# A change to a kernel

A Trainium2 kernel in raw Bass. Each change is traced through the code before it is run; then its result is given, and at the end why.

## The inputs

From the reference program:

~~~python
kernel_name = 'mk_decoder_postln_d2_seqx_r4_89a94b'
~~~

The reference program's inputs, by name, type and shape:

~~~text
x: float32 [8, 256, 512]
ctx_2048: float32 [8, 256, 512]
L0_attn_w_qkv: float32 [1536, 512]
L0_attn_w_out: float32 [512, 512]
L0_xattn_Wq: float32 [512, 512]
L0_xattn_bq: float32 [512]
L0_xattn_Wkv: float32 [512, 1024]
L0_xattn_bkv: float32 [1024]
L0_xattn_Wp: float32 [512, 512]
L0_xattn_bp: float32 [512]
L0_ffn_W0: float32 [2048, 512]
L0_ffn_bias0: float32 [2048]
L0_ffn_W1: float32 [512, 2048]
L0_ffn_bias1: float32 [512]
L1_attn_W_in: float32 [512, 1024]
L1_attn_conv_w: float32 [512, 512, 4]
L1_attn_conv_b: float32 [512]
L1_attn_W_x: float32 [512, 160]
L1_attn_W_dt: float32 [128, 512]
L1_attn_b_dt: float32 [512]
L1_attn_A_log: float32 [512, 16]
L1_attn_D: float32 [512]
L1_attn_W_out: float32 [512, 512]
L1_xattn_Wq: float32 [512, 512]
L1_xattn_Wg: float32 [512, 512]
L1_xattn_bg: float32 [512]
L1_xattn_Wkv: float32 [1024, 512]
L1_xattn_Wo: float32 [512, 512]
L1_ffn_gate: float32 [8, 512]
L1_ffn_expert_bias: float32 [8]
L1_ffn_w1: float32 [8, 256, 512]
L1_ffn_w2: float32 [8, 512, 256]
L1_ffn_w3: float32 [8, 256, 512]
L1_ffn_shared_w1: float32 [256, 512]
L1_ffn_shared_w2: float32 [512, 256]
L1_ffn_shared_w3: float32 [256, 512]
~~~

## The kernel

This version passes the check below. Parts that the changes do not touch are left out, as marked.

~~~python
from contextlib import ExitStack
import concourse.bass as bass
from concourse import mybir
F32 = mybir.dt.float32
F16 = mybir.dt.float16
BF16 = mybir.dt.bfloat16
I16 = mybir.dt.int16
ALU = mybir.AluOpType
ACT = mybir.ActivationFunctionType
AX = mybir.AxisListType
P = 128
B, S, D = 8, 256, 512
T = B * S
TT = T // P
TB = S // P
KD = D // P
H, HD = 16, 32
HQ = P // HD
EPS = 1e-5
SCALE = 1.0 / float(HD) ** 0.5
# ... lines 21 to 23 left out
ONE = 1
class Chain:
    def __init__(self, eng, sem, per=0, turn=0):
        self.eng, self.sem, self.per, self.turn, self.n = eng, sem, per, turn, 0
    def __call__(self, ins):
        self.n += 1
        ins.then_inc(self.sem, 1)
        self.eng.wait_ge(self.sem, ONE + self.turn * self.per + self.n)
    def end(self):
        assert self.n == self.per, (self.n, self.per)
def normalise(v, chain, y, out, ln, n):
    for t in range(TB):
        ins = v.bn_stats(ln.stats[:, t, :], y[:, t, :])
    chain(ins)
    v.sem_inc(ln.stats_seen, 1)
    for t in range(TB):
        ins = v.bn_aggr(ln.moments[:, t, :], ln.stats[:, t, :])
    chain(ins)
    v.tensor_scalar(ln.shifted[:, :], ln.moments[:, :, 1], EPS, None, ALU.add).then_inc(ln.shifted_ready, 1)
    v.wait_ge(ln.rstd_ready, ONE + n + 1)
    for t in range(TB):
        ins = v.tensor_scalar(out[:, t, :], y[:, t, :], ln.moments[:, t, 0:1], ln.rstd[:, t:t + 1],
                              ALU.subtract, ALU.mult)
    return ins
def inverse_root(g, ln, n):
    g.wait_ge(ln.shifted_ready, ONE + n + 1)
    g.tensor_tensor(ln.rstd[:, :], ln.shifted[:, :], ln.minus_half[:, :], ALU.pow).then_inc(ln.rstd_ready, 1)
# ... lines 51 to 61 left out
def flat(a):
    return a.rearrange("p a b -> p (a b)")
def spread(row, n):
    return row.rearrange("p (o d) -> p o d", o=1).to_broadcast([P, n, row.shape[-1]])
def each(col, n):
    return col.rearrange("p (h o) -> p h o", o=1).to_broadcast([P, col.shape[-1], n])
def transpose_tokens(pe, dst, src, ident):
    for t in range(TB):
        for c in range(KD):
            ins = pe.transpose(dst[:, c, t * P:(t + 1) * P], src[:, t, c * P:(c + 1) * P], ident[:, :])
    return ins
def to_features(pe, dst, w, at, xT, tiles=KD):
    for m in range(tiles):
        for c in range(KD):
            ins = pe.matmul(dst[:, m, :], w[:, c, at + m * P:at + (m + 1) * P], xT[:, c, :],
                            start=(c == 0), stop=(c == KD - 1))
    return ins
def to_tokens(pe, dst, xT, w, at=0, width=D, tiles=KD, first=True, last=True):
    for t in range(TB):
        for c in range(tiles):
            ins = pe.matmul(dst[:, t, :], xT[:, c, t * P:(t + 1) * P], w[:, c, at:at + width],
                            start=(first and c == 0), stop=(last and c == tiles - 1))
    return ins
def as_features(wide):
    return wide[:, :, :].rearrange("p t (a s) -> p (t a) s", s=S)
def inverse_roots(g, ln):
    g.memset(ln.minus_half[:, :], -0.5).then_inc(ln.half_set, 1)
    g.wait_ge(ln.half_set, ONE + 1)
    with g.Fori(0, B) as n:
        inverse_root(g, ln, n)
def stream(sp, load, store):
    load(0, 0)
    with sp.Fori(0, B // 2 - 1) as pair:
        load(pair, 1)
        store(pair, 0)
        load(pair + 1, 0)
        store(pair, 1)
    load(B // 2 - 1, 1)
    store(B // 2 - 1, 0)
    store(B // 2 - 1, 1)
class Phase:
# ... lines 103 to 113 left out
            self.nc.gpsimd.sem_clear(range(nums[0], nums[0] + n))
            nums = nums[n:]
        self.nc.all_engine_barrier()
    def __exit__(self, *a):
        return self.stack.__exit__(*a)
    def sb(self, name, shape, dt=F32):
        return self.stack.enter_context(self.nc.sbuf_tensor(f"{self.name}_{name}", shape, dt))
    def ps(self, name, shape, dt=F32):
        return self.stack.enter_context(self.nc.psum_tensor(f"{self.name}_{name}", shape, dt))
    def sem(self, name, start=ONE):
        self.sems.append(self.stack.enter_context(self.nc.semaphore(f"{self.name}_{name}")))
        if start:
            self.nc.gpsimd.sem_inc(self.sems[-1], start)
        return self.sems[-1]
    def block(self):
        self.nc.all_engine_barrier()
        return self.stack.enter_context(self.nc.Block())
def tokens(dram, b):
    return dram.rearrange("(b t p) d -> p b t d", p=P, t=TB)[:, bass.ds(b, 1), :, :].rearrange("p b t d -> p (b t) d")
def tiled(dram):
    return dram.rearrange("(k p) n -> p k n", p=P)
def over_partitions(dram, n):
    return dram.rearrange("(a n) -> a n", a=1).to_broadcast([P, n])
def self_attention(nc, A, x_in, x_out):
    with Phase(nc, "sa") as p:
        w_qkv = p.sb("w_qkv", [P, KD, 3 * D])
# ... lines 140 to 150 stand in the diff
        top = p.sb("top", [P, HQ, 2])
        neg = [p.sb(f"neg{s}", [P, HQ, 2]) for s in (0, 1)]
        total = p.sb("total", [P, TB, H])
        inv = p.sb("inv", [P, TB, H])
# ... lines 155 to 169 stand in the diff
        v_ps = p.sem("v_ps"); v_sb = p.sem("v_sb")
        sc_ps = p.sem("sc_ps"); sc_read = p.sem("sc_read")
        neg_ready = p.sem("neg_ready"); prob_ready = p.sem("prob_ready")
# ... lines 173 to 357 stand in the diff
                          ALU.add))
    chain(v.tensor_reduce(peak[:, :], heads(raw[:, :, :]), AX.X, ALU.max, apply_absolute_value=True))
    chain(v.tensor_scalar(scale[:, :], peak[:, :], factor / 127.0, 1e-8, ALU.mult, ALU.max))
    chain(v.reciprocal(inverse[:, :], scale[:, :]))
    if factor != 1.0:
        chain(v.tensor_scalar(inverse[:, :], inverse[:, :], factor, None, ALU.mult))
    chain(v.tensor_tensor(heads(raw[:, :, :]), heads(raw[:, :, :]),
                          inverse[:, :].rearrange("p (h o) -> p h o", o=1).to_broadcast([P, TB * H, HD]), ALU.mult))
def cross_projections(nc, A, x_in, keep):
    with Phase(nc, "xp") as p:
        w_q = p.sb("w_q", [P, KD, D])
        w_kv = p.sb("w_kv", [P, KD, 2 * D])
        b_q = p.sb("b_q", [P, D])
        b_k = p.sb("b_k", [P, D])
        b_v = p.sb("b_v", [P, KD])
        x = [p.sb(f"x{s}", [P, TB, D]) for s in (0, 1)]
        cT = [p.sb(f"cT{s}", [P, KD, S]) for s in (0, 1)]
        xT = p.sb("xT", [P, KD, S])
        raw = p.sb("raw", [P, TB, D])
        peak = p.sb("peak", [P, TB * H])
        scale = [p.sb(f"scale{i}", [P, TB * H]) for i in (0, 1)]
        inverse = p.sb("inverse", [P, TB * H])
        k_int = p.sb("k_int", [P, TB, D], BF16)
        k_val = p.sb("k_val", [P, TB, D])
        k_rest = p.sb("k_rest", [P, TB, D])
        k_split = [p.sb(f"k_split{s}", [P, TB, H, 3, HD], BF16) for s in (0, 1)]
# ... lines 384 to 387 left out
        wide = [p.ps(f"wide{s}", [P, TB, D]) for s in range(3)]
        vt_ps = [p.ps(f"vt_ps{s}", [P, TB, D], BF16) for s in (0, 1)]
        consts = p.sem("consts"); w_loaded = p.sem("w_loaded"); kv_loaded = p.sem("kv_loaded")
        x_loaded = [p.sem(f"x_loaded{s}") for s in (0, 1)]
        c_loaded = [p.sem(f"c_loaded{s}") for s in (0, 1)]
        xT_ps = p.sem("xT_ps"); xT_sb = p.sem("xT_sb")
        q_ps = p.sem("q_ps"); q_raw = p.sem("q_raw")
        k_ps = p.sem("k_ps"); k_raw = p.sem("k_raw")
        v_ps = p.sem("v_ps"); v_sb = p.sem("v_sb")
# ... lines 397 to 399 left out
        chain_v = p.sem("chain_v"); chain_g = p.sem("chain_g"); waited = p.sem("waited"); tail = p.sem("tail")
        block = p.block()
        @block.sync
        def _(sp):
            sp.dma_start(keep.ident[:, :], A["ident"]).then_inc(consts, 16)
            sp.dma_start(b_v[:, :], A["L0_xattn_bkv"][D:2 * D].rearrange("(k p) -> p k", p=P),
                         allow_slow_non_contiguous=True).then_inc(consts, 16)
            sp.dma_start(b_q[:, :], over_partitions(A["L0_xattn_bq"], D)).then_inc(consts, 16)
            sp.dma_start(b_k[:, :], over_partitions(A["L0_xattn_bkv"][0:D], D)).then_inc(consts, 16)
            sp.dma_start(w_kv[:, :, :], tiled(A["L0_xattn_Wkv"])).then_inc(kv_loaded, 16)
            sp.dma_start(w_q[:, :, :], tiled(A["L0_xattn_Wq"])).then_inc(w_loaded, 16)
            def load(pair, s):
                n = pair * 2 + s
                sp.wait_ge(xT_ps, ONE + pair * 2)
                sp.dma_start(x[s][:, :, :], tokens(x_in, n)).then_inc(x_loaded[s], 16)
                sp.wait_ge(v_ps, ONE + pair * 2)
                sp.dma_start(cT[s][:, :, :], tiled(A["ctxT"])[:, :, bass.ds(n * S, S)]).then_inc(c_loaded[s], 16)
# ... lines 417 to 421 left out
            stream(sp, load, keep_k)
# ... lines 423 to 425 left out
        def _(pe):
            pe.wait_ge(consts, ONE + 64)
            with pe.Fori(0, B // 2) as pair:
                for s in (0, 1):
                    n = pair * 2 + s
                    pe.wait_ge(x_loaded[s], ONE + pair * 16 + 16)
                    pe.wait_ge(v_sb, ONE + n)
                    for t in range(TB):
                        for c in range(KD):
                            ins = pe.transpose(wide[0][:, :, :].rearrange("p t (a s) -> p (t a) s", s=S)[:, c, t * P:(t + 1) * P],
                                               x[s][:, t, c * P:(c + 1) * P], keep.ident[:, :])
                    ins.then_inc(xT_ps, 1)
# ... lines 438 to 444 left out
                    ins.then_inc(k_ps, 1)
                    pe.wait_ge(xT_sb, ONE + n + 1)
                    pe.wait_ge(w_loaded, ONE + 16)
# ... lines 448 to 452 left out
                    ins.then_inc(q_ps, 1)
# ... lines 454 to 458 left out
                    ins.then_inc(v_ps, 1)
            pe.wait_ge(v_int_ready, ONE + 1)
            for i in range(TT // TB):
                if i >= 2:
                    pe.wait_ge(vt_read, ONE + i - 1)
                for t in range(TB):
                    for m in range(KD):
                        at = (i * TB + t) * P
# ... lines 467 to 470 left out
        def _(act):
            act.wait_ge(consts, ONE + 64)
            act.activation(keep.ident_b[:, :], keep.ident[:, :], ACT.Copy).then_inc(keep.ident_b_ready, 1)
            with act.Fori(0, B) as n:
                act.wait_ge(xT_ps, ONE + n + 1)
                act.wait_ge(q_ps, ONE + n)
                act.activation(xT[:, :, :].rearrange("p k s -> p (k s)"),
                               wide[0][:, :, :].rearrange("p t d -> p (t d)"), ACT.Copy).then_inc(xT_sb, 1)
            for i in range(TT // TB):
                act.wait_ge(vt_ready, ONE + i + 1)
                act.activation(keep.v_int[:, i * TB:(i + 1) * TB, :].rearrange("p t d -> p (t d)"),
                               vt_ps[i % 2][:, :, :].rearrange("p t d -> p (t d)"), ACT.Copy).then_inc(vt_read, 1)
            act.wait_ge(vt_read, ONE + TT // TB)
        @block.vector
        def _(v):
            v.wait_ge(consts, ONE + 64)
            with v.Fori(0, B // 2) as pair:
                for s in (0, 1):
                    n = pair * 2 + s
                    chain = Chain(v, chain_v, 5 + 6 + 1, n)
                    v.wait_ge(k_ps, ONE + n + 1)
# ... lines 492 to 494 left out
                    v.sem_inc(k_raw, 1)
# ... lines 496 to 498 left out
                    v.wait_ge(q_ps, ONE + n + 1)
                    quantise_rows(v, chain, wide[1], b_q[:, :], raw, peak, scale[1], inverse, SCALE)
                    v.sem_inc(q_raw, 1)
# ... lines 502 to 505 left out
                    v.wait_ge(v_ps, ONE + n + 1)
# ... lines 507 to 510 left out
                    ins.then_inc(v_sb, 1)
                    v.wait_ge(v_sb, ONE + n + 1)
                    chain.end()
            end = Chain(v, tail)
# ... lines 515 to 522 left out
        def _(g):
            with g.Fori(0, B // 2) as pair:
                for s in (0, 1):
                    n = pair * 2 + s
                    chain = Chain(g, chain_g, 5, n)
                    part = lambda i: k_split[s][:, :, :, i, :].rearrange("p t h d -> p (t h) d")
# ... lines 529 to 533 left out
                    g.sem_inc(waited, 1)
                    chain(g.tensor_scalar(part(0), heads(k_val), 1.0, None, ALU.mult))
                    chain(g.tensor_tensor(heads(k_rest), heads(k_val), part(0), ALU.subtract))
                    g.sem_inc(waited, 1)
                    chain(g.tensor_scalar(part(1), heads(k_rest), 1.0, None, ALU.mult))
                    chain(g.tensor_tensor(part(2), heads(k_rest), part(1), ALU.subtract))
                    g.sem_inc(k_split_ready, 1)
                    chain.end()
KEYS = 1024
SLOTS = 3
GROUP = 8
GROUPS = TT // GROUP
PREPS = 2 * TT // GROUP
PREP_AT = {2 + 3 * g: g for g in range(PREPS)}
USES = TT * GROUPS + PREPS
class Transposes:
# ... lines 550 to 559 left out
    def copied(self, eng, sems, h, u):
        e = self.by[u % USES]
        eng.wait_ge(sems[e], ONE + h * self.count[e] + sum(self.by[i] == e for i in range(u + 1)))
def cross_heads(nc, keep):
    tr = Transposes()
    with Phase(nc, "xh") as p:
# ... lines 566 to 570 left out
        scale = [p.sb(f"scale{s}", [P, TT]) for s in range(SLOTS)]
        minus = [p.sb(f"minus{s}", [P, TT]) for s in range(SLOTS)]
        prob = [p.sb(f"prob{s}", [P, 2 * KEYS], I16) for s in (0, 1)]
        probT = [p.sb(f"probT{s}", [P, TT, P], BF16) for s in (0, 1)]
        top = p.sb("top", [P, 3])
        low = p.sb("low", [P, 1])
        bias = [p.sb(f"bias{s}", [P, 1]) for s in (0, 1)]
        total = [p.sb(f"total{s}", [P, 2, TT]) for s in range(SLOTS)]
        both = p.sb("both", [P, TT])
        inv = p.sb("inv", [P, TT])
        sc = [p.ps(f"sc{i}", [P, KEYS]) for i in range(SLOTS)]
        tp = p.ps("tp", [P, GROUP * P], BF16)
# ... lines 583 to 587 left out
        rep_ready = p.sem("rep_ready"); head_ready = p.sem("head_ready"); chain_v = p.sem("chain_v"); chain_o = p.sem("chain_o")
# ... lines 589 to 598 left out
        def _(pe):
            def score(s, i):
                t, half = i // 2, i % 2
                for c in range(2):
                    at = half * KEYS + c * D
                    pe.matmul(row(s, i)[:, c * D:(c + 1) * D], qT[s][:, t * P:(t + 1) * P],
                              kT[s][:, at:at + D], start=True, stop=True).then_inc(scores_ready, 1)
# ... lines 606 to 619 left out
            def values(h, s, t, g):
                tr.copied(pe, copied, h, tr.use(t, g))
                for j in range(GROUP):
                    b = g * GROUP + j
                    ins = pe.matmul(o[:, t, :], probT[t % 2][:, b, :], v_head[s][:, b, :],
                                    start=(b == 0), stop=(b == TT - 1))
                if g == GROUPS - 1:
                    ins.then_inc(tile_done, 1)
# ... lines 628 to 665 left out
        def copy_out(eng, tr_out, s, h, t, g):
            u = tr.use(t, g)
            eng.wait_ge(tp_ready, ONE + h * USES + u + 1 + PREPS)
            if t is None:
                dst = (qT if g < PREPS // 2 else kT)[(s + 1) % SLOTS]
                at = (g * GROUP * P) % T
# ... lines 672 to 683 left out
        def _(act):
            copy = lambda out, src: act.activation(out, src, ACT.Copy)
            def exps(h, s, t, half):
                act.activation(prob[t % 2][:, half * KEYS:(half + 1) * KEYS], row(s, 2 * t + half)[:, :],
                               ACT.Exp, bias=bias[t % 2][:, :], scale=scale[s][:, t:t + 1],
                               accum_out=total[s][:, half, t:t + 1]).then_inc(exp_done, 1)
# ... lines 690 to 702 left out
        def _(v):
            copy = lambda out, src: v.tensor_copy(out, src)
            for g in range(PREPS):
                v.wait_ge(tp_ready, ONE + g + 1)
                dst = (qT if g < PREPS // 2 else kT)[0]
                at = (g * GROUP * P) % T
# ... lines 709 to 720 left out
            def maximum(h, s, i):
                scores = row(s, i % (2 * TT))
# ... lines 723 to 787 left out
def cross_output(nc, A, x_in, x_out, keep):
    with Phase(nc, "xo") as p:
# ... lines 790 to 794 left out
        oT = p.sb("oT", [P, KD, S])
        y = p.sb("y", [P, TB, D])
        y_out = [p.sb(f"y_out{s}", [P, TB, D]) for s in (0, 1)]
        ln = Norm(p)
        oT_psum = [p.ps(f"oT_psum{s}", [P, KD, S]) for s in (0, 1)]
        y_psum = [p.ps(f"y_psum{s}", [P, TB, D]) for s in (0, 1)]
        w_loaded = p.sem("w_loaded")
        x_loaded = [p.sem(f"x_loaded{s}") for s in (0, 1)]
        o_loaded = [p.sem(f"o_loaded{s}") for s in (0, 1)]
        stored = [p.sem(f"stored{s}") for s in (0, 1)]
        oT_ps = p.sem("oT_ps"); oT_sb = p.sem("oT_sb"); y_ps = p.sem("y_ps"); y_read = p.sem("y_read")
# ... lines 806 to 808 left out
        def _(sp):
            sp.dma_start(w[:, :, :], tiled(A["L0_xattn_Wp"])).then_inc(w_loaded, 16)
            sp.dma_start(b[:, :], over_partitions(A["L0_xattn_bp"], D)).then_inc(w_loaded, 16)
            def load(pair, s):
                n = pair * 2 + s
                sp.wait_ge(oT_ps, ONE + pair * 2)
                sp.dma_start(o[s][:, :, :].rearrange("p t d -> p (t d)"),
                             keep.o[:, bass.ds(n * TB, TB), :].rearrange("p t d -> p (t d)")).then_inc(o_loaded[s], 16)
                sp.wait_ge(xb_ready, ONE + pair * 2)
                sp.dma_start(x[s][:, :, :], tokens(x_in, n)).then_inc(x_loaded[s], 16)
            def store(pair, s):
                sp.wait_ge(y_done, ONE + pair * 2 + s + 1)
                sp.dma_start(tokens(x_out, pair * 2 + s), y_out[s][:, :, :]).then_inc(stored[s], 16)
# ... lines 822 to 886 left out
        keep.ident = keep.sb("ident", [P, P])
# ... lines 888 to 898 left out
def gelu_ffn(nc, A, x_in, x_out):
# ... lines 900 to 902 left out
    with Phase(nc, "gf") as p:
# ... lines 904 to 909 left out
        ident = p.sb("ident", [P, P])
        x = [p.sb(f"x{s}", [P, TB, D]) for s in (0, 1)]
        xT = p.sb("xT", [P, KD, S], F16)
# ... lines 913 to 915 left out
        y_out = [p.sb(f"y_out{s}", [P, TB, D]) for s in (0, 1)]
        ln = Norm(p)
# ... lines 918 to 921 left out
        consts = p.sem("consts")
        w_loaded = [p.sem(f"w_loaded{i}") for i in (0, 1)]
        top_ready = p.sem("top_ready"); rest_ready = p.sem("rest_ready"); mid_ready = p.sem("mid_ready")
        split = p.sem("split")
        x_loaded = [p.sem(f"x_loaded{s}") for s in (0, 1)]
        x_free = [p.sem(f"x_free{s}") for s in (0, 1)]
        stored = [p.sem(f"stored{s}") for s in (0, 1)]
        xT_ps = p.sem("xT_ps"); xT_sb = p.sem("xT_sb"); hid_ps = p.sem("hid_ps"); hid_sb = p.sem("hid_sb")
        y_ps = p.sem("y_ps"); y_read = p.sem("y_read"); y_done = p.sem("y_done"); chain_v = p.sem("chain_v")
# ... lines 931 to 946 left out
            def load(pair, s):
                sp.wait_ge(x_free[s], ONE + pair)
                sp.dma_start(x[s][:, :, :], tokens(x_in, pair * 2 + s)).then_inc(x_loaded[s], 16)
            def store(pair, s):
                sp.wait_ge(y_done, ONE + pair * 2 + s + 1)
                sp.dma_start(tokens(x_out, pair * 2 + s), y_out[s][:, :, :]).then_inc(stored[s], 16)
# ... lines 953 to 1030 left out
def state_space(nc, A, x_in, x_out):
# ... lines 1032 to 1035 left out
    HALF = N // 2
# ... lines 1037 to 1042 left out
        w_out = p.sb("w_out", [P, KD, D])
        ident = p.sb("ident", [P, P])
# ... lines 1045 to 1049 left out
        xT = [p.sb(f"xT{s}", [P, KD, S]) for s in (0, 1)]
# ... lines 1051 to 1065 left out
        part = [p.sb(f"part{s}", [P, 2, S]) for s in (0, 1)]
        total = p.sb("total", [P, S])
# ... lines 1068 to 1070 left out
        y_out = p.sb("y_out", [P, TB, D])
        ln = Norm(p)
# ... lines 1073 to 1075 left out
        consts = p.sem("consts"); a_ready = p.sem("a_ready"); w_loaded = p.sem("w_loaded")
        conv_loaded = p.sem("conv_loaded"); rest_loaded = p.sem("rest_loaded"); padded = p.sem("padded")
        x_loaded = p.sem("x_loaded"); res_loaded = p.sem("res_loaded"); stored = p.sem("stored")
        xT_ps = p.sem("xT_ps"); xT_sb = p.sem("xT_sb"); xc_ps = p.sem("xc_ps"); xc_sb = p.sem("xc_sb")
# ... lines 1080 to 1087 left out
        chain_y = p.sem("chain_y"); chain_z = p.sem("chain_z")
        block = p.block()
        def steps(eng, step):
            step(-2, 0, False, False, False, True)
            step(-1, 1, False, False, True, True)
            step(0, 0, False, True, True, True)
            with eng.Fori(0, (B - 4) // 2) as pair:
                step(pair * 2 + 1, 1, True, True, True, True)
                step(pair * 2 + 2, 0, True, True, True, True)
            step(B - 3, 1, True, True, True, True)
            step(B - 2, 0, True, True, True, False)
            step(B - 1, 1, True, True, False, False)
            step(B, 0, True, False, False, False)
# ... lines 1101 to 1113 left out
            def step(n, s, has_y, back, has_a, has_b):
                if has_b and not (isinstance(n, int) and n + 3 >= B):
                    sp.wait_ge(xT_ps, ONE + n + 3)
                    sp.dma_start(x[:, :, :], tokens(x_in, n + 3)).then_inc(x_loaded, 16)
                if has_y:
                    sp.wait_ge(y_done, ONE + n - 1)
                    sp.dma_start(y[:, :, :], tokens(x_in, n - 1)).then_inc(res_loaded, 16)
                if has_a:
                    slot = bc_dram[(1 - s):(2 - s), :]
                    sp.wait_ge(dbc_sb, ONE + n + 2)
                    sp.dma_start(slot.rearrange("o (n t) -> (o n) t", t=S), bc[:, :]).then_inc(bc_out, 16)
                if has_y:
                    sp.wait_ge(y_done, ONE + n)
                    sp.dma_start(tokens(x_out, n - 1), y_out[:, :, :]).then_inc(stored, 16)
                if has_a:
                    sp.wait_ge(bc_out, ONE + 16 * (n + 2))
                    sp.wait_ge(drive_ready, ONE + (n + 1) * CHUNKS)
                    sp.dma_start(flat(b_all[:, :, :]), slot[:, 0:N * S].to_broadcast([P, N * S])).then_inc(b_in, 16)
                    sp.wait_ge(weighted, ONE + (n + 1) * CHUNKS)
                    sp.dma_start(flat(c_all[:, :, :]), slot[:, N * S:2 * N * S].to_broadcast([P, N * S])).then_inc(c_in, 16)
# ... lines 1134 to 1377 left out
        ident = p.sb("ident", [P, P])
# ... lines 1379 to 1383 left out
        xT = p.sb("xT", [P, KD, S])
        low = p.sb("low", [P, TB * D])
        k = p.sb("k", [P, TB, D])
        val = p.sb("val", [P, TB, D])
# ... lines 1388 to 1393 left out
        oT = p.sb("oT", [P, KD, S])
        y = p.sb("y", [P, TB, D])
        y_out = [p.sb(f"y_out{s}", [P, TB, D]) for s in (0, 1)]
        ln = Norm(p)
# ... lines 1398 to 1400 left out
        consts = p.sem("consts"); w_loaded = p.sem("w_loaded"); kv_loaded = p.sem("kv_loaded"); ones_set = p.sem("ones_set")
        x_loaded = [p.sem(f"x_loaded{s}") for s in (0, 1)]
        c_loaded = [p.sem(f"c_loaded{s}") for s in (0, 1)]
        x_free = [p.sem(f"x_free{s}") for s in (0, 1)]
        stored = [p.sem(f"stored{s}") for s in (0, 1)]
        xT_ps = p.sem("xT_ps"); xT_sb = p.sem("xT_sb"); k_ps = p.sem("k_ps"); k_sb = p.sem("k_sb")
        v_ps = p.sem("v_ps"); v_sb = p.sem("v_sb"); q_ps = p.sem("q_ps"); q_sb = p.sem("q_sb")
# ... lines 1408 to 1410 left out
        oT_ps = p.sem("oT_ps"); oT_sb = p.sem("oT_sb"); y_ps = p.sem("y_ps"); y_done = p.sem("y_done")
        chain_v = p.sem("chain_v")
# ... lines 1413 to 1422 left out
            def load(pair, s):
                n = pair * 2 + s
                sp.wait_ge(v_ps, ONE + pair * 2)
                sp.dma_start(cT[s][:, :, :], tiled(A["ctxT"])[:, :, bass.ds(n * S, S)]).then_inc(c_loaded[s], 16)
                sp.wait_ge(x_free[s], ONE + pair)
                sp.dma_start(x[s][:, :, :], tokens(x_in, n)).then_inc(x_loaded[s], 16)
            def store(pair, s):
                sp.wait_ge(y_done, ONE + pair * 2 + s + 1)
                sp.dma_start(tokens(x_out, pair * 2 + s), y_out[s][:, :, :]).then_inc(stored[s], 16)
# ... lines 1432 to 1541 left out
def experts(nc, A, x_in, x_out):
    E = 8
# ... lines 1544 to 1553 left out
        bias = p.sb("bias", [P, E])
        order = p.sb("order", [P, E])
        ident = p.sb("ident", [P, P])
        ident_b = p.sb("ident_b", [P, P], BF16)
        x = [p.sb(f"x{s}", [P, TB, D]) for s in (0, 1)]
        xT = p.sb("xT", [P, KD, S])
# ... lines 1560 to 1573 left out
        y_out = [p.sb(f"y_out{s}", [P, TB, D]) for s in (0, 1)]
        ln = Norm(p)
# ... lines 1576 to 1578 left out
        tp = [p.ps(f"tp{i}", [P, KD, S], BF16) for i in (0, 1)]
        consts = p.sem("consts"); ident_ready = p.sem("ident_ready"); s_loaded = p.sem("s_loaded"); e_loaded = p.sem("e_loaded", start=0)
        x_loaded = [p.sem(f"x_loaded{s}") for s in (0, 1)]
        x_free = [p.sem(f"x_free{s}") for s in (0, 1)]
        stored = [p.sem(f"stored{s}") for s in (0, 1)]
        xT_ps = p.sem("xT_ps"); xT_sb = p.sem("xT_sb"); r_ps = p.sem("r_ps"); r_exp = p.sem("r_exp")
        xe_ready = p.sem("xe_ready"); tp_ps = p.sem("tp_ps"); tp_sb = p.sem("tp_sb")
        up_ps = p.sem("up_ps"); act_ready = p.sem("act_ready"); hid_ready = p.sem("hid_ready"); down = p.sem("down")
        y_done = p.sem("y_done"); chain_v = p.sem("chain_v")
# ... lines 1588 to 1597 left out
            def load(pair, s):
                sp.wait_ge(x_free[s], ONE + pair)
                sp.dma_start(x[s][:, :, :], tokens(x_in, pair * 2 + s)).then_inc(x_loaded[s], 16)
            def store(pair, s):
                sp.wait_ge(y_done, ONE + pair * 2 + s + 1)
                sp.dma_start(tokens(x_out, pair * 2 + s), y_out[s][:, :, :]).then_inc(stored[s], 16)
# ... lines 1604 to 1763 left out
    A = {k[3:]: nc.dram_tensor(k, a.shape, mybir.dt.from_np(a.dtype), kind="ExternalInput").ap()
         for k, a in arrays.items()}
# ... lines 1766 to 1769 left out
~~~

## The check

Each version is built for the chip and then run in the instruction-level simulator with its race detector on. The run must end, and the outputs must be finite and agree with the reference within bounds. A version can fail by a data race, a semaphore race, a deadlock, NaN or inf, wrong values, a read of memory that it has not written, or a refusal by the build. The simulator fills memory that was never written with NaN and refuses most reads of bytes that still belong to an earlier tile. The race detector takes semaphore waits and drains, with what follows from them, as order. Queue order serves between TensorE's matmuls and transposes, except in the row-tile case below; on another engine it does not order a compute instruction's write after an earlier compute instruction's read, whatever the distance. It also counts as data races, when nothing orders them, two engines on one PSUM bank and 32-partition quadrant, reads included; two matmuls from different row tiles of one tiling mode into one bank and quadrant; and two Pool instructions in which different Q7 cores both read or both write the same 16 partitions, the cores being counted from each operand's start partition. A wait on an engine's compute instruction covers its earlier compute instructions. Most reads of SBUF or PSUM bytes last written under another tensor's name are refused, padding included.

## Change 1, to the kernel above

~~~diff
--- before.py
+++ after.py
@@ -140,11 +140,11 @@
         w_out = p.sb("w_out", [P, KD, D])
         ident = p.sb("ident", [P, P])
         mask = p.sb("mask", [P, 3, P])
-        x = [p.sb(f"x{s}", [P, TB, D]) for s in (0, 1)]
-        xT = [p.sb(f"xT{s}", [P, KD, S]) for s in (0, 1)]
-        q = p.sb("q", [P, KD, S])
-        k = p.sb("k", [P, KD, S])
-        val = p.sb("val", [P, TB, D])
+        x = p.sb("x", [P, TB, D])
+        xT = p.sb("xT", [P, KD, S])
+        q = [p.sb(f"q{s}", [P, KD, S]) for s in (0, 1)]
+        k = [p.sb(f"k{s}", [P, KD, S]) for s in (0, 1)]
+        val = [p.sb(f"val{s}", [P, TB, D]) for s in (0, 1)]
         masked = p.sb("masked", [P, HQ, 3, P])
         prob = [p.sb(f"prob{s}", [P, HQ, 3, P]) for s in (0, 1)]
         probT = [p.sb(f"probT{s}", [P, HQ, P]) for s in range(3)]
@@ -155,15 +155,14 @@
         o = p.sb("o", [P, TB, D])
         oT = p.sb("oT", [P, KD, S])
         y = p.sb("y", [P, TB, D])
-        y_out = [p.sb(f"y_out{s}", [P, TB, D]) for s in (0, 1)]
+        y_out = p.sb("y_out", [P, TB, D])
         ln = Norm(p)
-        wide = [p.ps(f"wide{s}", [P, TB, D]) for s in (0, 1)]
+        o_psum = p.ps("o_psum", [P, TB, D])
+        wide = p.ps("wide", [P, TB, D])
         sc = p.ps("sc", [P, 3, D])
         tp = p.ps("tp", [P, HQ, P])
         consts = p.sem("consts"); w_loaded = p.sem("w_loaded"); wo_loaded = p.sem("wo_loaded")
-        x_loaded = [p.sem(f"x_loaded{s}") for s in (0, 1)]
-        x_free = [p.sem(f"x_free{s}") for s in (0, 1)]
-        stored = [p.sem(f"stored{s}") for s in (0, 1)]
+        x_loaded = p.sem("x_loaded"); res_loaded = p.sem("res_loaded"); stored = p.sem("stored")
         xT_ps = p.sem("xT_ps"); xT_sb = p.sem("xT_sb")
         q_ps = p.sem("q_ps"); q_sb = p.sem("q_sb")
         k_ps = p.sem("k_ps"); k_sb = p.sem("k_sb")
@@ -173,185 +172,213 @@
         tp_ps = p.sem("tp_ps"); tp_sb = p.sem("tp_sb")
         o_ps = p.sem("o_ps"); o_sb = p.sem("o_sb")
         oT_ps = p.sem("oT_ps"); oT_sb = p.sem("oT_sb")
-        y_ps = p.sem("y_ps"); y_done = p.sem("y_done")
-        chain_v = p.sem("chain_v")
+        y_ps = p.sem("y_ps"); y_read = p.sem("y_read"); y_done = p.sem("y_done")
+        chain_v = p.sem("chain_v"); chain_y = p.sem("chain_y")
         block = p.block()
+        def steps(eng, step, after_first=False):
+            if not after_first:
+                step(-1, 1, False, False, True)
+            step(0, 0, False, True, True)
+            with eng.Fori(0, (B - 4) // 2) as pair:
+                step(pair * 2 + 1, 1, True, True, True)
+                step(pair * 2 + 2, 0, True, True, True)
+            step(B - 3, 1, True, True, True)
+            step(B - 2, 0, True, True, True)
+            step(B - 1, 1, True, True, False)
+            step(B, 0, True, False, False)
         @block.sync
         def _(sp):
             sp.dma_start(ident[:, :], A["ident"]).then_inc(consts, 16)
+            sp.dma_start(x[:, :, :], tokens(x_in, 0)).then_inc(x_loaded, 16)
+            sp.dma_start(w_qkv[:, :, :], tiled(A["w_qkvT"])).then_inc(w_loaded, 16)
             sp.dma_start(mask[:, :, :], A["window_mask"]).then_inc(consts, 16)
-            sp.dma_start(w_qkv[:, :, :], tiled(A["w_qkvT"])).then_inc(w_loaded, 16)
             sp.dma_start(w_out[:, :, :], tiled(A["w_outT"])).then_inc(wo_loaded, 16)
-            def load(pair, s):
-                sp.wait_ge(x_free[s], ONE + pair)
-                sp.dma_start(x[s][:, :, :], tokens(x_in, pair * 2 + s)).then_inc(x_loaded[s], 16)
-            def store(pair, s):
-                sp.wait_ge(y_done, ONE + pair * 2 + s + 1)
-                sp.dma_start(tokens(x_out, pair * 2 + s), y_out[s][:, :, :]).then_inc(stored[s], 16)
-            stream(sp, load, store)
-            for s in (0, 1):
-                sp.wait_ge(stored[s], ONE + 16 * (B // 2))
+            def step(n, s, has_y, back, has_a):
+                if has_a and not (isinstance(n, int) and n + 2 >= B):
+                    sp.wait_ge(xT_ps, ONE + n + 2)
+                    sp.dma_start(x[:, :, :], tokens(x_in, n + 2)).then_inc(x_loaded, 16)
+                if has_y:
+                    sp.wait_ge(y_done, ONE + n - 1)
+                    sp.dma_start(y[:, :, :], tokens(x_in, n - 1)).then_inc(res_loaded, 16)
+                    sp.wait_ge(y_done, ONE + n)
+                    sp.dma_start(tokens(x_out, n - 1), y_out[:, :, :]).then_inc(stored, 16)
+            steps(sp, step)
+            sp.wait_ge(stored, ONE + 16 * B)
         @block.gpsimd
         def _(g):
             inverse_roots(g, ln)
         @block.tensor
         def _(pe):
-            pe.wait_ge(consts, ONE + 32)
-            pe.wait_ge(w_loaded, ONE + 16)
-            with pe.Fori(0, B // 2) as pair:
-                for s in (0, 1):
-                    n = pair * 2 + s
-                    pe.wait_ge(x_loaded[s], ONE + pair * 16 + 16)
-                    pe.wait_ge(q_sb, ONE + n)
-                    pe.wait_ge(o_sb, ONE + n)
-                    for t in range(TB):
-                        for c in range(KD):
-                            ins = pe.transpose(wide[0][:, :, :].rearrange("p t (a s) -> p (t a) s", s=S)[:, c, t * P:(t + 1) * P],
-                                               x[s][:, t, c * P:(c + 1) * P], ident[:, :])
-                    ins.then_inc(xT_ps, 1)
-                    pe.wait_ge(xT_sb, ONE + n + 1)
-                    pe.wait_ge(y_done, ONE + n)
-                    for i, (at, ps_ready) in enumerate(((0, q_ps), (D, k_ps))):
-                        dst = wide[1 - i][:, :, :].rearrange("p t (a s) -> p (t a) s", s=S)
-                        for m in range(KD):
-                            for c in range(KD):
-                                ins = pe.matmul(dst[:, m, :], w_qkv[:, c, at + m * P:at + (m + 1) * P],
-                                                xT[s][:, c, :], start=(c == 0), stop=(c == KD - 1))
-                        ins.then_inc(ps_ready, 1)
-                    pe.wait_ge(q_sb, ONE + n + 1)
-                    for t in range(TB):
-                        for c in range(KD):
-                            ins = pe.matmul(wide[1][:, t, :], xT[s][:, c, t * P:(t + 1) * P],
-                                            w_qkv[:, c, 2 * D:3 * D], start=(c == 0), stop=(c == KD - 1))
-                    ins.then_inc(v_ps, 1)
-                    def scores(r):
-                        pe.wait_ge(sc_read, ONE + n * HQ + r)
-                        rows = slice(r * HD, (r + 1) * HD)
+            def step(n, s, has_y, back, has_a):
+                def scores(r):
+                    pe.wait_ge(sc_read, ONE + n * HQ + r)
+                    rows = slice(r * HD, (r + 1) * HD)
+                    for j in range(HQ):
+                        pe.matmul(sc[:, 0, j * P:(j + 1) * P], q[s][rows, j, 0:P], k[s][rows, j, 0:P],
+                                  start=True, stop=True, tile_position=(r * HD, 0))
+                    for j in range(HQ):
+                        ins = pe.matmul(sc[:, 1 + j // 2, (j % 2) * S:(j % 2 + 1) * S], q[s][rows, j, P:S],
+                                        k[s][rows, j, :], start=True, stop=True, tile_position=(r * HD, 0))
+                    ins.then_inc(sc_ps, 1)
+                def values(r):
+                    pe.wait_ge(prob_ready, ONE + n * HQ + r + 1)
+                    for part in range(3):
+                        pe.wait_ge(tp_sb, ONE + (n * HQ + r) * 3 + part)
                         for j in range(HQ):
-                            pe.matmul(sc[:, 0, j * P:(j + 1) * P], q[rows, j, 0:P], k[rows, j, 0:P],
-                                      start=True, stop=True, tile_position=(r * HD, 0))
-                        for j in range(HQ):
-                            ins = pe.matmul(sc[:, 1 + j // 2, (j % 2) * S:(j % 2 + 1) * S], q[rows, j, P:S],
-                                            k[rows, j, :], start=True, stop=True, tile_position=(r * HD, 0))
-                        ins.then_inc(sc_ps, 1)
-                    def values(r):
-                        pe.wait_ge(prob_ready, ONE + n * HQ + r + 1)
-                        for part in range(3):
-                            g = (n * HQ + r) * 3 + part
-                            pe.wait_ge(tp_sb, ONE + g)
-                            for j in range(HQ):
-                                ins = pe.transpose(tp[:, j, :], prob[r % 2][:, j, part, :], ident[:, :])
-                            ins.then_inc(tp_ps, 1)
-                        pe.wait_ge(tp_sb, ONE + (n * HQ + r) * 3 + 3)
-                        for j in range(HQ):
-                            h = j * HQ + r
-                            cols = slice(h * HD, (h + 1) * HD)
-                            pe.matmul(wide[0][:, 0, cols], probT[0][:, j, :], val[:, 0, cols], start=True, stop=True)
-                            pe.matmul(wide[0][:, 1, cols], probT[1][:, j, :], val[:, 0, cols], start=True, stop=False)
-                            ins = pe.matmul(wide[0][:, 1, cols], probT[2][:, j, :], val[:, 1, cols], start=False, stop=True)
-                        ins.then_inc(o_ps, 1)
+                            ins = pe.transpose(tp[:, j, :], prob[r % 2][:, j, part, :], ident[:, :])
+                        ins.then_inc(tp_ps, 1)
+                    pe.wait_ge(tp_sb, ONE + (n * HQ + r) * 3 + 3)
+                    for j in range(HQ):
+                        h = j * HQ + r
+                        cols = slice(h * HD, (h + 1) * HD)
+                        pe.matmul(o_psum[:, 0, cols], probT[0][:, j, :], val[s][:, 0, cols], start=True, stop=True)
+                        pe.matmul(o_psum[:, 1, cols], probT[1][:, j, :], val[s][:, 0, cols], start=True, stop=False)
+                        ins = pe.matmul(o_psum[:, 1, cols], probT[2][:, j, :], val[s][:, 1, cols], start=False, stop=True)
+                    ins.then_inc(o_ps, 1)
+                if back:
                     pe.wait_ge(k_sb, ONE + n + 1)
                     scores(0)
+                if has_y:
+                    pe.wait_ge(o_sb, ONE + n)
+                    pe.wait_ge(v_sb, ONE + (n + 1 if back else n))
+                    transpose_tokens(pe, as_features(wide), o, ident).then_inc(oT_ps, 1)
+                    pe.wait_ge(oT_sb, ONE + n)
+                    to_tokens(pe, wide, oT, w_out).then_inc(y_ps, 1)
+                if back:
+                    scores(1)
                     pe.wait_ge(v_sb, ONE + n + 1)
-                    for r in range(HQ):
-                        if r + 1 < HQ:
-                            scores(r + 1)
-                        values(r)
-                    pe.wait_ge(o_sb, ONE + n + 1)
-                    for t in range(TB):
-                        for c in range(KD):
-                            ins = pe.transpose(wide[1][:, :, :].rearrange("p t (a s) -> p (t a) s", s=S)[:, c, t * P:(t + 1) * P],
-                                               o[:, t, c * P:(c + 1) * P], ident[:, :])
-                    ins.then_inc(oT_ps, 1)
-                    pe.wait_ge(oT_sb, ONE + n + 1)
-                    pe.wait_ge(wo_loaded, ONE + 16)
-                    for t in range(TB):
-                        for c in range(KD):
-                            ins = pe.matmul(wide[1][:, t, :], oT[:, c, t * P:(t + 1) * P], w_out[:, c, :],
-                                            start=(c == 0), stop=(c == KD - 1))
-                    ins.then_inc(y_ps, 1)
+                    values(0)
+                if has_a:
+                    pe.wait_ge(x_loaded, ONE + 16 * (n + 2))
+                    if has_y:
+                        pe.wait_ge(y_read, ONE + n)
+                    elif back:
+                        pe.wait_ge(v_sb, ONE + n + 1)
+                    transpose_tokens(pe, as_features(wide), x, ident).then_inc(xT_ps, 1)
+                if back:
+                    scores(2)
+                if has_a:
+                    pe.wait_ge(xT_sb, ONE + n + 2)
+                    if not back:
+                        pe.wait_ge(w_loaded, ONE + 16)
+                    to_features(pe, as_features(wide), w_qkv, 0, xT).then_inc(q_ps, 1)
+                if back:
+                    values(1)
+                    scores(3)
+                if has_a:
+                    pe.wait_ge(q_sb, ONE + n + 2)
+                    to_features(pe, as_features(wide), w_qkv, D, xT).then_inc(k_ps, 1)
+                if back:
+                    values(2)
+                if has_a:
+                    pe.wait_ge(k_sb, ONE + n + 2)
+                    to_tokens(pe, wide, xT, w_qkv, at=2 * D).then_inc(v_ps, 1)
+                if back:
+                    values(3)
+            pe.wait_ge(consts, ONE + 32)
+            step(-1, 1, False, False, True)
+            pe.wait_ge(wo_loaded, ONE + 16)
+            steps(pe, step, after_first=True)
         @block.scalar
         def _(act):
-            with act.Fori(0, B // 2) as pair:
-                for s in (0, 1):
-                    n = pair * 2 + s
-                    act.wait_ge(xT_ps, ONE + n + 1)
-                    act.activation(xT[s][:, :, :].rearrange("p k s -> p (k s)"),
-                                   wide[0][:, :, :].rearrange("p t d -> p (t d)"), ACT.Copy).then_inc(xT_sb, 1)
-                    act.wait_ge(q_ps, ONE + n + 1)
-                    act.wait_ge(sc_ps, ONE + n * HQ)
-                    act.activation(q[:, :, :].rearrange("p k s -> p (k s)"),
-                                   wide[1][:, :, :].rearrange("p t d -> p (t d)"), ACT.Copy).then_inc(q_sb, 1)
-                    act.wait_ge(k_ps, ONE + n + 1)
-                    act.activation(k[:, :, :].rearrange("p k s -> p (k s)"),
-                                   wide[0][:, :, :].rearrange("p t d -> p (t d)"), ACT.Copy).then_inc(k_sb, 1)
-                    act.wait_ge(v_ps, ONE + n + 1)
-                    act.wait_ge(o_ps, ONE + n * HQ)
-                    act.activation(val[:, :, :].rearrange("p t d -> p (t d)"),
-                                   wide[1][:, :, :].rearrange("p t d -> p (t d)"), ACT.Copy).then_inc(v_sb, 1)
-                    for r in range(HQ):
-                        act.wait_ge(neg_ready, ONE + n * HQ + r + 1)
-                        if r >= 2:
-                            act.wait_ge(tp_ps, ONE + (n * HQ + r - 1) * 3)
-                        else:
-                            act.wait_ge(tp_ps, ONE + n * HQ * 3)
-                        for j in range(HQ):
-                            h = j * HQ + r
-                            act.activation(prob[r % 2][:, j, 0, :], masked[:, j, 0, :], ACT.Exp, scale=SCALE,
-                                           bias=neg[r % 2][:, j, 0:1], accum_out=total[:, 0, h:h + 1])
-                            ins = act.activation(prob[r % 2][:, j, 1:3, :].rearrange("p a b -> p (a b)"),
-                                                 masked[:, j, 1:3, :].rearrange("p a b -> p (a b)"), ACT.Exp,
-                                                 scale=SCALE, bias=neg[r % 2][:, j, 1:2],
-                                                 accum_out=total[:, 1, h:h + 1])
-                        ins.then_inc(prob_ready, 1)
-                    act.wait_ge(oT_ps, ONE + n + 1)
-                    act.activation(oT[:, :, :].rearrange("p k s -> p (k s)"),
-                                   wide[1][:, :, :].rearrange("p t d -> p (t d)"), ACT.Copy).then_inc(oT_sb, 1)
+            def step(n, s, has_y, back, has_a):
+                copy = lambda dst, src: act.activation(flat(dst[:, :, :]), flat(src[:, :, :]), ACT.Copy)
+                def exps(r):
+                    act.wait_ge(neg_ready, ONE + n * HQ + r + 1)
+                    if r >= 2:
+                        act.wait_ge(tp_ps, ONE + (n * HQ + r - 1) * 3)
+                    else:
+                        act.wait_ge(tp_ps, ONE + n * HQ * 3)
+                    for j in range(HQ):
+                        h = j * HQ + r
+                        act.activation(prob[r % 2][:, j, 0, :], masked[:, j, 0, :], ACT.Exp, scale=SCALE,
+                                       bias=neg[r % 2][:, j, 0:1], accum_out=total[:, 0, h:h + 1])
+                        ins = act.activation(prob[r % 2][:, j, 1:3, :].rearrange("p a b -> p (a b)"),
+                                             masked[:, j, 1:3, :].rearrange("p a b -> p (a b)"), ACT.Exp,
+                                             scale=SCALE, bias=neg[r % 2][:, j, 1:2],
+                                             accum_out=total[:, 1, h:h + 1])
+                    ins.then_inc(prob_ready, 1)
+                if has_y:
+                    act.wait_ge(oT_ps, ONE + n)
+                    copy(oT, wide).then_inc(oT_sb, 1)
+                if back:
+                    exps(0)
+                    exps(1)
+                if has_a:
+                    act.wait_ge(xT_ps, ONE + n + 2)
+                    copy(xT, wide).then_inc(xT_sb, 1)
+                if back:
+                    exps(2)
+                if has_a:
+                    act.wait_ge(q_ps, ONE + n + 2)
+                    if has_y:
+                        act.wait_ge(sc_ps, ONE + n * HQ)
+                    copy(q[1 - s], wide).then_inc(q_sb, 1)
+                if back:
+                    exps(3)
+                if has_a:
+                    act.wait_ge(k_ps, ONE + n + 2)
+                    copy(k[1 - s], wide).then_inc(k_sb, 1)
+                    act.wait_ge(v_ps, ONE + n + 2)
+                    if has_y:
+                        act.wait_ge(o_ps, ONE + n * HQ)
+                    copy(val[1 - s], wide).then_inc(v_sb, 1)
+            steps(act, step)
         @block.vector
         def _(v):
             v.wait_ge(consts, ONE + 32)
-            with v.Fori(0, B // 2) as pair:
-                for s in (0, 1):
-                    n = pair * 2 + s
-                    chain = Chain(v, chain_v, 2 * HQ + 2 + 2, n)
-                    def soften(r):
-                        v.wait_ge(sc_ps, ONE + n * HQ + r + 1)
-                        v.wait_ge(prob_ready, ONE + n * HQ + r)
-                        v.tensor_tensor(masked[:, :, 0, :], sc[:, 0, :].rearrange("p (j c) -> p j c", c=P),
-                                        mask[:, 0:1, :].to_broadcast([P, HQ, P]), ALU.add)
-                        chain(v.tensor_tensor(masked[:, :, 1:3, :].rearrange("p j a c -> p j (a c)"),
-                                              sc[:, 1:3, :].rearrange("p b (j c) -> p (b j) c", c=S),
-                                              mask[:, 1:3, :].rearrange("p (o a) c -> p o (a c)", o=1)
-                                              .to_broadcast([P, HQ, S]), ALU.add))
-                        v.sem_inc(sc_read, 1)
-                        v.tensor_reduce(top[:, :, 0], masked[:, :, 0, :], AX.X, ALU.max)
-                        chain(v.tensor_reduce(top[:, :, 1], masked[:, :, 1:3, :].rearrange("p j a c -> p j (a c)"),
-                                              AX.X, ALU.max))
-                        v.tensor_scalar(neg[r % 2][:, :, :], top[:, :, :], -SCALE, None, ALU.mult)\
-                            .then_inc(neg_ready, 1)
-                    def copies(r):
-                        for part in range(3):
-                            v.wait_ge(tp_ps, ONE + (n * HQ + r) * 3 + part + 1)
-                            v.wait_ge(o_ps, ONE + n * HQ + r)
-                            v.tensor_copy(probT[part][:, :, :], tp[:, :, :]).then_inc(tp_sb, 1)
+            def step(n, s, has_y, back, has_a):
+                chain = Chain(v, chain_v, 2 * HQ + 1, n)
+                last = Chain(v, chain_y, 3, n - 1)
+                def soften(r):
+                    v.wait_ge(sc_ps, ONE + n * HQ + r + 1)
+                    v.wait_ge(prob_ready, ONE + n * HQ + r)
+                    v.tensor_tensor(masked[:, :, 0, :], sc[:, 0, :].rearrange("p (j c) -> p j c", c=P),
+                                    mask[:, 0:1, :].to_broadcast([P, HQ, P]), ALU.add)
+                    chain(v.tensor_tensor(masked[:, :, 1:3, :].rearrange("p j a c -> p j (a c)"),
+                                          sc[:, 1:3, :].rearrange("p b (j c) -> p (b j) c", c=S),
+                                          mask[:, 1:3, :].rearrange("p (o a) c -> p o (a c)", o=1)
+                                          .to_broadcast([P, HQ, S]), ALU.add))
+                    v.sem_inc(sc_read, 1)
+                    v.tensor_reduce(top[:, :, 0], masked[:, :, 0, :], AX.X, ALU.max)
+                    chain(v.tensor_reduce(top[:, :, 1], masked[:, :, 1:3, :].rearrange("p j a c -> p j (a c)"),
+                                          AX.X, ALU.max))
+                    v.tensor_scalar(neg[r % 2][:, :, :], top[:, :, :], -SCALE, None, ALU.mult)\
+                        .then_inc(neg_ready, 1)
+                def copies(r):
+                    for part in range(3):
+                        v.wait_ge(tp_ps, ONE + (n * HQ + r) * 3 + part + 1)
+                        v.wait_ge(o_ps, ONE + n * HQ + r)
+                        v.tensor_copy(probT[part][:, :, :], tp[:, :, :]).then_inc(tp_sb, 1)
+                if back:
                     soften(0)
-                    for r in range(HQ):
-                        if r + 1 < HQ:
-                            soften(r + 1)
-                        copies(r)
+                if has_y:
+                    v.wait_ge(y_ps, ONE + n)
+                    v.wait_ge(res_loaded, ONE + 16 * n)
+                    last(v.tensor_tensor(y[:, :, :], wide[:, :, :], y[:, :, :], ALU.add))
+                    v.sem_inc(y_read, 1)
+                if back:
+                    soften(1)
+                    copies(0)
+                if has_y:
+                    v.wait_ge(stored, ONE + 16 * (n - 1))
+                    normalise(v, last, y, y_out, ln, n - 1).then_inc(y_done, 1)
+                    last.end()
+                if back:
+                    soften(2)
+                    copies(1)
+                    soften(3)
+                    copies(2)
+                    copies(3)
                     chain(v.reciprocal(inv[:, :, :], total[:, :, :]))
                     v.wait_ge(o_ps, ONE + (n + 1) * HQ)
                     v.wait_ge(oT_ps, ONE + n)
                     v.tensor_tensor(o[:, :, :].rearrange("p t (h d) -> p (t h) d", d=HD),
-                                    wide[0][:, :, :].rearrange("p t (h d) -> p (t h) d", d=HD),
+                                    o_psum[:, :, :].rearrange("p t (h d) -> p (t h) d", d=HD),
                                     inv[:, :, :].rearrange("p t (h o) -> p (t h) o", o=1)
                                     .to_broadcast([P, TB * H, HD]), ALU.mult).then_inc(o_sb, 1)
-                    v.wait_ge(y_ps, ONE + n + 1)
-                    chain(v.tensor_tensor(y[:, :, :], wide[1][:, :, :], x[s][:, :, :], ALU.add))
-                    v.sem_inc(x_free[s], 1)
-                    v.wait_ge(stored[s], ONE + pair * 16)
-                    normalise(v, chain, y, y_out[s], ln, n).then_inc(y_done, 1)
                     chain.end()
+            steps(v, step)
 def quantise_rows(v, chain, ps, bias, raw, peak, scale, inverse, factor):
     heads = lambda a: a.rearrange("p t (h d) -> p (t h) d", d=HD)
     chain(v.tensor_tensor(raw[:, :, :], ps[:, :, :], bias.rearrange("p (o d) -> p o d", o=1).to_broadcast([P, TB, D]),
~~~

### Trace

1. Hunks in order.
   - Buffers: `x`, `xT`, `y_out` become single; `q`, `k`, `val` become pairs.
   - PSUM: `wide` pair becomes `o_psum` and `wide`, each [128,2,512] fp32, 2 banks.
   - Semaphores: `x_loaded`, `res_loaded`, `stored` single; `x_free` gone; `y_read`, `chain_y` new.
   - `steps` pipelines the batch: step n does the back of n, the output of n-1 and the front of n+1.
   - sync, tensor, scalar and vector bodies are rewritten; gpsimd is kept.

2. Space. SBUF: `x` -4 KiB, `xT` -4, `y_out` -4, `q`/`k`/`val` +12: net zero. PSUM: o_psum 2, wide 2, sc 3, tp [128,4,128] fp32 1, so 8 banks, as before.

3. Step coverage. B=8: -1, 0, Fori of 2 pairs (1,2),(3,4), then 5, 6, 7, 8. The parity s is 1,0,1,0,...,1(5),0(6),1(7),0(8), so s = n mod 2. The front at step n writes `q[1 - s]` for batch n+1, whose parity is 1-s. Step 6 has has_a and makes batch 7; step 7 has none.

4. Sync x loads. Batch 0 is loaded up front. Step n loads n+2 after `xT_ps >= ONE+n+2`; xT_ps reaches that when batch n+1 has been transposed. Step -1 loads batch 1 after xT_ps 1 of batch 0. Step 5 loads 7; step 6 is an int with n+2=8, skipped. In Fori, n is at most 4, n+2=6. x_loaded for batch n+1 is 16(n+2): step -1 waits 16, step 0 waits 32. Since each load is issued after the previous one was consumed, at most one is in flight, and the count is exact.

5. consts. Two DMAs, 16 each, in flight together; `pe.wait_ge(consts, ONE + 32)` and the vector's wait take the full total. Scalar reads no consts directly. w_loaded and wo_loaded each have one DMA.

6. Sync y. At step n, `y_done >= ONE+n-1`, then DMA into `y`, res_loaded to 16n. Step 1: y_done >= 1, immediate. Step 2 waits for y_done 1, whose increment rides on the second of normalise's final tensor_scalars; the check says a wait on a compute instruction covers its engine's earlier compute instructions, so reads of `y` are closed. Vector waits `res_loaded >= 16n`, then adds in place. The in-place `y` as output and second input is the same elementwise pattern: single instruction, no hazard. Only one PSUM input. Then store after `y_done >= n`; vector waits `stored >= 16(n-1)` before rewriting `y_out`. Step 1 waits 0, step 2 waits 16. The final wait 16*8 matches stores from steps 1..8.

7. Does sync block the cycle? Sync step n waits xT_ps n+2, y_done n-1, y_done n in turn. y_done n is produced in vector step n's middle; the x load for n+2 was issued before. res load for step n+1 needs y_done n, already met. So no hold-up: PE step n+1's transpose of x uses the load from sync step n, ahead of its y waits.

8. PE buffer `wide`, steady step n. `scores(0)` after k_sb n+1. Output: waits `o_sb >= n` and `v_sb >= n+1`: the previous front's last reader of `wide` (v copy of batch n) is done. Transposes o into wide, oT_ps n; waits oT_sb n; y matmul overwrites wide; y_ps n. Vector reads, y_read n. PE waits `y_read >= n` before transposing x. At step 0 y_read is absent, `elif back` waits v_sb 1. At step -1 wide is untouched. Then xT_sb n+2, q over wide; q_sb n+2, k; k_sb n+2, v; next step v_sb. At n=B, `v_sb >= n` = 8 and back is false: total of 8. Does vector's y_read fire as `last` waits for its own add? Chain waits the add's semaphore, then `sem_inc`; closed.

9. Scalar writes. `copy(xT, wide)` for batch n+1 overwrites xT, last read by the v matmul of batch n; the act queue waited v_ps n+1 in the prior step. q[1-s] last held batch n-1; `sc_ps >= n*HQ` covers all scores of batches 0..n-1, for both q and k, as k follows on the same queue. Is the write-after-read recognised for k? The wait stands earlier on the engine, so yes. val[1-s]: `o_ps >= n*HQ` covers values of n-1. Step 0 lacks has_y but writes slot 1 for the first time. oT: rewritten after oT_ps n; prior reader is y matmul n-1, earlier on PE than that transpose; covered.

10. o_psum. values(0) of batch n writes after `prob_ready`, `tp_sb`; the vector's read of o_psum for n-1 must be finished. In steady steps PE has waited `o_sb >= n` in has_y. Step 0 is first use. Groups within banks: each (t=1, cols) group starts and ends before the next, so first_mm clears only the bits of finished sums. PE versus vector on bank: o_ps n+1 times HQ before reading. Closed.

11. Vector `o` write waits `oT_ps >= n`: transposes of batch n-1's o done. `inv` reads total; are the exps complete? copies(3) waits on tp_ps, whose transposes follow prob_ready; exps(0) of the next batch writes `total` only after neg_ready of the next batch, later than `chain(v.reciprocal...)`. Previous inv reader: the o multiply of n-1, whose o_sb the PE awaited, then oT_ps n. Vector has passed y_ps n, so ordered.

12. Chain counts. chain: soften 4 × 2 = 8 plus reciprocal 1 = 9 = 2*HQ+1. `last`: add 1, normalise 2 = 3. Turn n-1 begins at 0. Calls alternate on separate semaphores, so each keeps its order. ln: n-1 runs 0..7; gpsimd loops B with `shifted_ready >= n+1`. `ln.shifted_ready` is raised as in normalise. `n - 1` with Fori expressions is used in `Chain.turn * per`, arithmetic on expressions.

13. Does interleaving softens and output deadlock? Vector: soften(0), add (y_ps), soften(1), copies(0), normalise, soften(2), copies(1), soften(3), copies(2), copies(3). PE: scores(0), o/y, scores(1), values(0), x transpose, scores(2), q, values(1), scores(3), k, values(2), v, values(3). Act: oT, exps0, exps1, xT, exps2, q, exps3, k, v.
   - scores(1) needs sc_read 1 from soften(0): fine.
   - soften(1) needs prob_ready 1, exps0: act has done oT first. Fine.
   - values(0) needs exps0 and copies(0): vector reaches copies(0). Fine.
   - act xT precedes exps2; PE's x transpose needs only values(0) and y_read. exps2 waits tp_ps for r=0: values(0). soften(2) needs exps1. scores(2) needs sc_read 2. Fine.
   - PE q needs xT_sb; act q comes after exps2, which needs soften(2), which needs scores(2), issued before q. Fine.
   - values(1) needs exps1 and copies(1), which follows soften(2). scores(3) needs sc_read 3. k needs q_sb, which needs exps2: fine.
   - soften(3) follows copies(1), needs scores(3), and exps2. exps3 needs soften(3) and tp_ps of r=1. values(2) needs k issued, exps2, copies(2). act k follows exps3; PE v waits k_sb after values(2): exps3 does not need values(2). Fine.
   - values(3) after v. Act v copy awaits v_ps and o_ps of n-1 only.
   - normalise precedes soften(2), needing gpsimd and stored n-1: sync issues that with y_done n-1. Fine.

14. `neg`, `masked`, `top` reuse. soften(0) of n+1 waits prob_ready (n+1)*HQ, covering exps3's reads. neg[r%2] written in soften(r) after prob_ready r, exps(r-1), which covers exps(r-2). prob[r%2] for r=0,1 waits tp_ps n*HQ*3: all earlier transposes. `top` write in the next soften follows the unwaited neg tensor_scalar's read; a wait on prob_ready intervenes, through neg_ready on act. Closed.

15. Row tiles in sc: scores(r+1) at another tile row writes the same bank after sc_read r+1, which vector issues after reading scores r: ordered. But scores row tile (32-row K) vs full-array matmuls write different banks. Sc_ps is on the last matmul.

16. y_done, first use: normalise's `stored` wait at step 1 is `ONE+0`. Semaphore races: `wait_ge(y_done, ONE+n-1)` has one incrementer; res_loaded has one DMA in flight, since the next needs y_done. `stored` one at a time, but the next store is issued after y_done, which follows stored n-1. Closed.

17. Forecast: nothing above stays open. The riskiest access is PE's reuse of `wide` for x after the y sum, closed by `pe.wait_ge(y_read, ONE + n)`. The remaining doubt is in unseen lines such as `Norm`.

Verdict before the run: it passes the check (chance of passing: 85 in 100).

### Result

The version deadlocked.

~~~text
DeadlockException: Deadlock detected!
simulate(): machine quiescent with 15 timeline(s) still parked — deadlock:
  Core 0: DVE waits for SP, SP waits for PE, PE waits for DVE.
  The program has branches, so an instruction said to be still to come may never run.
  Core 0: DVE is stuck at I-2177 (TensorTensor, kernel.py:358): sa_res_loaded (Sem108) is 1 and must be >= 17. SP I-129 (DMACopy, kernel.py:202) would add 16, but comes 4 instructions after I-16020, where SP is stuck; 5 more instructions would add to it.
  Core 0: SP is stuck at I-16020 (FusedRegOps, just before kernel.py:199): sa_xT_ps (Sem110) is 3 and must be >= 4. PE I-560 (Matmult, kernel.py:71) would add 1, but comes 31 instructions after I-521, where PE is stuck; 3 more instructions would add to it.
  Core 0: PE is stuck at I-521 (Matmult, kernel.py
~~~

## Trying a fix

SP's `sa_xT_ps` is 3 and must be 4. With ONE = 1 and `ONE + n + 2`, SP is in step 1, before the x load of batch 3. That count needs PE's transpose of batch 2, also in step 1, behind `pe.wait_ge(y_read, ONE + n)`. The first `y_read` follows the vector's add, where DVE wants `sa_res_loaded` at 17 and has 1. The 16 come from SP's DMA into `y`, which stands after the parked wait in the same step. PE's own line is cut, but its wait for DVE fits. The change's order in SP's `step` closed the cycle. The residual load must not stand behind that `xT_ps` wait; swapping the two keeps every buffer guard. `state_space` has the same order but waits on `n + 3` in a passing kernel, so it stays.

~~~diff
--- before.py
+++ after.py
@@ -195,10 +195,11 @@
             sp.dma_start(w_out[:, :, :], tiled(A["w_outT"])).then_inc(wo_loaded, 16)
             def step(n, s, has_y, back, has_a):
+                if has_y:
+                    sp.wait_ge(y_done, ONE + n - 1)
+                    sp.dma_start(y[:, :, :], tokens(x_in, n - 1)).then_inc(res_loaded, 16)
                 if has_a and not (isinstance(n, int) and n + 2 >= B):
                     sp.wait_ge(xT_ps, ONE + n + 2)
                     sp.dma_start(x[:, :, :], tokens(x_in, n + 2)).then_inc(x_loaded, 16)
                 if has_y:
-                    sp.wait_ge(y_done, ONE + n - 1)
-                    sp.dma_start(y[:, :, :], tokens(x_in, n - 1)).then_inc(res_loaded, 16)
                     sp.wait_ge(y_done, ONE + n)
                     sp.dma_start(tokens(x_out, n - 1), y_out[:, :, :]).then_inc(stored, 16)
~~~

The residual load now needs only `y_done` of n-1, already met by the previous step's store, so the add, `y_read` and the transpose can follow. The x load still precedes the wait on `y_done` n, so PE's next transpose finds its data. DMA counts, tiles and space totals are unchanged, and `y` is still guarded by `y_done`. The remaining risk is a second fault past step 1, which the deadlock hid, in the pipelined `wide` reuse or in left-out lines such as `Norm`. Chance of passing: 88 in 100.

The patched version passed the check.

The run confirms that taking the `y` load out from behind the `xT_ps` wait ends the deadlock; the patched version was not run on a chip. The patch cures the fault and gives up no overlap. The `y` load could instead stand at the end of SP's preceding step, after that step's store where it has one; batch 0's would stand in step 0, which has none. The forecast's "already met by the previous step's store" is false at n = 1: step 0 stores nothing, and the start value meets that wait. The `n + 3` in `state_space` does not by itself make that order safe: its first stage runs one batch further ahead, so the awaited transpose is again in the same step, and what that transpose waits for is in left-out lines.

## Why change 1 failed

The rule that decides it comes from the code and the message: a queue's later DMA cannot issue while its earlier wait is unmet, so an awaited event must not depend on that DMA. Before the change there was no residual load to misplace: the sum read `x[s]`, and each x load's own wait was on `x_free[s]`, raised after an earlier sum. A chip would hang too, since the Trainium skill's page on debugging hangs names unsatisfiable semaphore waits as a cause; not run.

The trace in hindsight. Step 7 went wrong: "So no hold-up", with "the x load for n+2 was issued before". That load is in the same step, ahead of the `y` load. Step 4 had stated its condition correctly, "`xT_ps` reaches that when batch n+1 has been transposed", but it was not carried into step 7. Step 6 called step 1's wait `y_done >= 1` "immediate" without counting the wait in front of it.

Step 13 walked vector, PE and scalar for deadlock and took up SP only for `stored`, treating the `y` sum as ready, though step 8 had put `y_read` before the x transpose. Its "vector reaches copies(0)" was therefore false at n = 1, and so was step 17's "nothing above stays open". Step 13's claim that the x transpose "needs only values(0) and y_read" also leaves out `x_loaded`, another wait on SP, though at n = 1 step 0's load serves it. PE had not even come to its `y_read` wait: by the code and the message's 31 instructions, it was likely parked in `values(0)`, on the `tp_sb` wait before the second part, which `copies(0)` serves after the sum.

Writing SP's step 1 in order beside PE's and the vector's shows the cycle, and all of it is printed. Steps 4 and 8, from which it follows, hold.

To carry over. When a change interleaves pipeline stages, walk the DMA queue as one more in-order engine in the deadlock check: for each wait on it, list the loads queued behind it and ask whether the awaited event needs any of them.
